# A change to a kernel

A Trainium2 kernel in raw Bass for eight cores. Each change is traced through the code before it is run; then its result is given, and at the end why.

## The inputs

From the reference program:

~~~python
kernel_name = 'mk_sandwich_d1_jaxref_2048_504ff4'
def setup_inputs(seed: int = 0):
    np.random.seed(seed)
    _w = jnp.asarray
    def _L0_attn_setup():
        import jax, jax.numpy as jnp
        import numpy as np
        NUM_HEADS = 16
        def _l2_normalize_complex(z):
            n = jnp.sqrt(jnp.sum(jnp.abs(z) ** 2, axis=-1, keepdims=True))
            return z / n
        key = jax.random.key(seed)
        k1, k2, k3, k4 = jax.random.split(key, 4)
        B, S, D = (4, 4096, 2048)
        scale = 1.0 / np.sqrt(D)
        return {'x': jax.random.normal(k1, (B, S, D), dtype=jnp.float32), 'W_q': jax.random.normal(k2, (D, D), dtype=jnp.float32) * scale, 'W_kv': jax.random.normal(k3, (D, D), dtype=jnp.float32) * scale, 'W_o': jax.random.normal(k4, (D, D), dtype=jnp.float32) * scale}
    _L0_attn_in = _L0_attn_setup()
    def _L0_ffn_setup():
        import jax, jax.numpy as jnp
        import numpy as np
        K = 2
        SCALING = 16.0 / 16.0
        key = jax.random.key(seed)
        ks = jax.random.split(key, 7)
        B, T, D, O, E, R = (2, 4096, 2048, 2048, 8, 16)
        return {'x': jax.random.normal(ks[0], (B, T, D), dtype=jnp.float32), 'W': jax.random.normal(ks[1], (O, D), dtype=jnp.float32) * (1.0 / np.sqrt(D)), 'b': jax.random.normal(ks[2], (O,), dtype=jnp.float32) * 0.02, 'lora_A': jax.random.normal(ks[3], (E, R, D), dtype=jnp.float32) * (1.0 / np.sqrt(D)), 'lora_B': jax.random.normal(ks[4], (E, O, R), dtype=jnp.float32) * 0.02, 'gate_w': jax.random.normal(ks[5], (E, D), dtype=jnp.float32) * 0.02, 'gate_b': jax.random.normal(ks[6], (E,), dtype=jnp.float32) * 0.02}
    _L0_ffn_in = _L0_ffn_setup()
    _d = {
        "L0_attn_x": _L0_attn_in["x"],
        "L0_attn_W_q": _L0_attn_in["W_q"],
        "L0_attn_W_kv": _L0_attn_in["W_kv"],
        "L0_attn_W_o": _L0_attn_in["W_o"],
        "L0_ffn_W": _L0_ffn_in["W"],
        "L0_ffn_b": _L0_ffn_in["b"],
        "L0_ffn_lora_A": _L0_ffn_in["lora_A"],
        "L0_ffn_lora_B": _L0_ffn_in["lora_B"],
        "L0_ffn_gate_w": _L0_ffn_in["gate_w"],
        "L0_ffn_gate_b": _L0_ffn_in["gate_b"],
    }
    _x0 = _d["L0_attn_x"]
    _d["L0_attn_x"] = jax.random.normal(jax.random.fold_in(jax.random.key(seed), 1), (8, 2048, 2048), dtype=_x0.dtype)
    del _x0
    return _d
~~~

## The kernel

This version passes the check below.

~~~python
import numpy as np
import ml_dtypes
import concourse.bass as bass
import concourse.mybir as mybir
from concourse.bass_utils import run_bass_kernel_spmd
F32 = mybir.dt.float32
BF16 = mybir.dt.bfloat16
AF = mybir.ActivationFunctionType
ALU = mybir.AluOpType
D = 2048
S = 2048
NT = 16
HD = 128
NCH = 16
NSET = 16
EPS = 1e-5
NCORES = 8
BF = ml_dtypes.bfloat16
def _host_consts():
    j = np.arange(HD)
    f = np.arange(64)
    ang = 2.0 * np.pi * (np.outer(f, j) % HD) / HD
    alt = np.where(j % 2 == 0, 1.0, -1.0)
    fwd = np.zeros((HD, HD))
    fwd[:64] = np.cos(ang) / 8.0
    fwd[64:] = -np.sin(ang) / 8.0
    fwd[0] = (1.0 + alt) / 16.0
    fwd[64] = (1.0 - alt) / 16.0
    inv = np.zeros((HD, HD))
    inv[:, :64] = np.cos(ang).T / 128.0
    inv[:, 64:] = -np.sin(ang).T / 128.0
    inv[:, 0] = (1.0 + alt) / 256.0
    inv[:, 64] = (1.0 - alt) / 256.0
    bones = np.zeros((HD, HD))
    bones[:64, :64] = 1.0
    bones[64:, 64:] = 1.0
    sgn = -np.ones((HD, 1), dtype=np.float32)
    sgn[0] = 1.0
    sgn[64] = 1.0
    return dict(phit=np.ascontiguousarray(fwd.T).astype(BF), psi=inv.astype(BF),
                bones=bones.astype(BF), ident=np.eye(HD).astype(BF), sgn=sgn)
def slot_of(s, b):
    return 2 * b + s if s < 2 else 8 + 4 * (s - 2) + b
SLOTS = [(i % 2, i // 2) for i in range(8)] + [(s, b) for s in range(2, NSET) for b in range(4)]
LAST = len(SLOTS) - 1
NPART = [8, 8, 8, 4]
def fold_w_at(s, a):
    if s < 3:
        return 8 * s + 4 * a
    if s < 11:
        return 24 + 16 * (s - 3) + 4 * a
    return 152 + 8 * (s - 11) + 4 * a
def fold_o_at(h):
    return 24 + 16 * (h // 2) + 8 + 4 * (h % 2)
FIRST_FOLDS = [4, 5, 6, 7, 0, 1, 2, 3, 4, 5, 6, 7, 4, 5, 6, 7]
NFOLD = 192
def fold_bank(n):
    return FIRST_FOLDS[n] if n < 16 else 4 + n % 3
def fold_before(n):
    for m in range(n - 1, -1, -1):
        if fold_bank(m) == fold_bank(n):
            return m
    return None
def by_dve(n):
    return n < 24 and n % 2 == 1
def copied_act(n):
    return n // 2 + 1 if n < 24 else n - 11
def copied_dve(n):
    return (n + 1) // 2
def raw_slot_w(s, a):
    return 2 * s + a if s < 2 else a
def raw_count_w(s):
    return 1 if s < 2 else s
def quarters(t):
    return [1, 0, 2, 3] if t == 15 else [0, 1, 2, 3]
def ybank(t, nn):
    return 2 * ((2 * t + nn // 2) % 4) + nn % 2
def fbank(t, nn):
    return 2 * ((2 * t + nn // 2) % 3) + nn % 2
def build_nc():
    nc = bass.Bass("TRN2", target_bir_lowering=False,
                   dynamic_dma_scratch_size=16384)
    xt_d = nc.dram_tensor("xt", [4, 128, 8192], F32, kind="ExternalInput")
    x_d = nc.dram_tensor("x", [S, D], F32, kind="ExternalInput")
    wq_d = nc.dram_tensor("wq", [D, D], F32, kind="ExternalInput")
    wkv_d = nc.dram_tensor("wkv", [D, D], F32, kind="ExternalInput")
    wot_d = nc.dram_tensor("wot", [D, D], F32, kind="ExternalInput")
    wt_d = nc.dram_tensor("wt", [D, D], F32, kind="ExternalInput")
    agw_d = nc.dram_tensor("agw", [128, NCH * 136], F32, kind="ExternalInput")
    bbt_d = nc.dram_tensor("bbt", [128, D], F32, kind="ExternalInput")
    bias_d = nc.dram_tensor("bias", [128, D], F32, kind="ExternalInput")
    gb_d = nc.dram_tensor("gb", [128, 8], F32, kind="ExternalInput")
    phit_d = nc.dram_tensor("phit", [HD, HD], BF16, kind="ExternalInput")
    psi_d = nc.dram_tensor("psi", [HD, HD], BF16, kind="ExternalInput")
    bones_d = nc.dram_tensor("bones", [HD, HD], BF16, kind="ExternalInput")
    ident_d = nc.dram_tensor("ident", [HD, HD], BF16, kind="ExternalInput")
    sgn_d = nc.dram_tensor("sgn", [HD, 1], F32, kind="ExternalInput")
    x1s_d = nc.dram_tensor("x1s", [S, D], BF16, kind="Internal")
    xns_d = nc.dram_tensor("xns", [NT, 128, D], BF16, kind="Internal")
    wos_d = nc.dram_tensor("wos", [128, 4 * 8192], BF16, kind="Internal")
    out_d = nc.dram_tensor("out", [S, D], F32, kind="ExternalOutput")
    XT = nc.alloc_sbuf_tensor("XT", [128, 32768], BF16)
    VH = nc.alloc_sbuf_tensor("VH", [128, 32768], BF16)
    WK = nc.alloc_sbuf_tensor("WK", [128, 39936], BF16)
    XTF = XT.bitcast(F32)
    WKF = WK.bitcast(F32)
    PHIT = nc.alloc_sbuf_tensor("PHIT", [HD, HD], BF16)
    PSI = nc.alloc_sbuf_tensor("PSI", [HD, HD], BF16)
    BONES = nc.alloc_sbuf_tensor("BONES", [HD, HD], BF16)
    IDENT = nc.alloc_sbuf_tensor("IDENT", [HD, HD], BF16)
    SM = nc.alloc_sbuf_tensor("SM", [128, 144], F32)
    RAW = [WK[:, i * 2048:(i + 1) * 2048] for i in range(4)]
    WF = [WK[:, 8192 + i * 4096:8192 + (i + 1) * 4096] for i in range(3)]
    KT = WK[:, 20480:24576]
    QT = WK[:, 24576:28672]
    KT2 = VH[:, 10 * 2048:12 * 2048]
    KC = WK[:, 28672:32768]
    SQ2 = [WK[:, 32768 + i * 1536:32768 + i * 1536 + 1024] for i in range(2)]
    SQS = [WK[:, 33792 + i * 1536:33792 + i * 1536 + 512] for i in range(2)]
    LNT = [WKF[:, 17920 + i * 512:17920 + (i + 1) * 512] for i in range(2)]
    INV = [WK[:, 37888 + i * 512:37888 + (i + 1) * 512] for i in range(2)]
    T1A = VH[:, 14 * 2048:16 * 2048]
    T1B = WK[:, 0:4096]
    STG = [VH[:, 12 * 2048:13 * 2048], VH[:, 13 * 2048:14 * 2048]]
    AGW = WK[:, 28672:30848]
    BBT = WK[:, 32896:34944]
    X = [WK[:, 32896:34944], WK[:, 34944:36992]]
    XN = WK[:, 36992:39040]
    XNF = WKF[:, 18496:19520]
    XB = [WK[:, 28672:30720], WK[:, 30848:32896]]
    XAS = [WK[:, 39040 + i * 128:39040 + (i + 1) * 128] for i in range(2)]
    XAST = [WK[:, 39296 + i * 128:39296 + (i + 1) * 128] for i in range(2)]
    BIAS = XTF[:, 2048:4096]
    X1R = [XT[:, 8192 + i * 2048:8192 + (i + 1) * 2048] for i in range(3)]
    Y = [XTF[:, 7168 + i * 2048:7168 + (i + 1) * 2048] for i in range(3)]
    def xb_index(t):
        return t - 13 if t >= 14 else t % 2
    def xb_uses(t):
        return 0 if t == 15 else 7 if t == 14 else t // 2
    def xpairs(t):
        n = [14336, 15424][t % 2]
        return WKF[:, n:n + 1024]
    def xb_index(t):
        return t % 2
    def xb_uses(t):
        return t // 2
    def xblocks(t):
        return XB[t % 2]
    def xn_rows(t):
        return X1R[2] if t == 0 else VH[:, t * 2048:(t + 1) * 2048]
    def xn(t, c):
        return xn_rows(t).rearrange("p (b n v) -> p b v n", b=8, v=2)[:, c // 2, c % 2, :]
    def wchunk(c, lo, hi):
        base = WK if c < 14 else XT
        off = c * 2048 if c < 14 else (c - 14) * 2048
        return base[:, off + lo:off + hi]
    SGN = SM[:, 0:1]
    EPSC = SM[:, 1:2]
    ZERO = SM[:, 2:3]
    SUM = [SM[:, 3 + i:4 + i] for i in range(2)]
    NMEAN = [SM[:, 5 + i:6 + i] for i in range(2)]
    ST = SM[:, 8:32]
    MV = SM[:, 32:34]
    LV = SM[:, 34:35]
    RS = SM[:, 35:36]
    NMR = SM[:, 36:37]
    ST3 = SM[:, 40:64]
    MV3 = SM[:, 64:66]
    LV3 = SM[:, 66:67]
    RS3 = SM[:, 67:68]
    GBB = SM[:, 72:80]
    LG = SM[:, 80:88]
    M8 = SM[:, 88:96]
    EX = SM[:, 96:104]
    W8 = SM[:, 104:112]
    NM1 = SM[:, 112:113]
    GS = SM[:, 113:114]
    GR = SM[:, 114:115]
    PS = nc.alloc_psum_tensor("PS", [128, 4096], F32)
    PSB = PS.bitcast(BF16)
    def bank(b, lo=0, hi=512):
        return PS[:, b * 512 + lo:b * 512 + hi]
    def spec(s):
        if s == 2:
            return KT2
        return KT if s % 2 == 0 else QT
    def spec_block(s, b):
        return spec(s).rearrange("p (r t) -> p r t", r=2)[:, :, b * 512:(b + 1) * 512]
    def sem(name):
        return nc.alloc_semaphore(name)
    d_phit, d_bones, d_sgn = sem("d_phit"), sem("d_bones"), sem("d_sgn")
    d_psi, d_ident, d_gb = sem("d_psi"), sem("d_ident"), sem("d_gb")
    d_raw = [sem("d_raw%d" % i) for i in range(4)]
    d_xt = [[sem("d_xt%d_%d" % (b, k)) for k in range(NPART[b])] for b in range(4)]
    d_stg = [[sem("d_stg%d%d" % (i, r)) for r in range(2)] for i in range(2)]
    d_wo = [sem("d_wo%d" % i) for i in range(4)]
    d_x = [sem("d_x%d" % i) for i in range(2)]
    d_w = [sem("d_w%d" % i) for i in range(16)]
    d_agw, d_bbt, d_bias = sem("d_agw"), sem("d_bbt"), sem("d_bias")
    d_x1s = [sem("d_x1s%d" % i) for i in range(2)]
    d_x1r = [sem("d_x1r%d" % i) for i in range(3)]
    d_xns = [sem("d_xns%d" % i) for i in range(2)]
    d_xn = [sem("d_xn%d" % i) for i in range(NT)]
    d_out = [sem("d_out%d" % i) for i in range(3)]
    d_fin = [sem("d_fin%d" % i) for i in range(4)]
    folded = sem("pe_folded")
    projected = sem("pe_projected")
    normed = sem("pe_normed")
    multiplied = sem("pe_multiplied")
    headed = sem("pe_headed")
    turned = sem("pe_turned")
    fed = sem("pe_fed")
    summed = sem("act_summed")
    copied_a = sem("act_copied")
    evacuated = sem("act_evacuated")
    logged = sem("act_logged")
    inverted = sem("act_inverted")
    rstd_y = sem("act_rstd_y")
    rstd_x = sem("act_rstd_x")
    rstd_f = sem("act_rstd_f")
    exped = sem("act_exped")
    turned_out = sem("act_turned_out")
    shifted = sem("act_shifted")
    eps_set = sem("dve_eps_set")
    centered = sem("dve_centered")
    copied_d = sem("dve_copied")
    squared = sem("dve_squared")
    scaled = sem("dve_scaled")
    scanned = sem("dve_scanned")
    qt_used = sem("dve_qt_used")
    vh_made = sem("dve_vh_made")
    var_y = sem("dve_var_y")
    x1_half = sem("dve_x1_half")
    var_x = sem("dve_var_x")
    xn_made = sem("dve_xn_made")
    turned_x = sem("dve_turned_x")
    maxed = sem("dve_maxed")
    gated = sem("dve_gated")
    added = sem("dve_added")
    var_f = sem("dve_var_f")
    nmr_made = sem("dve_nmr_made")
    finished = sem("dve_finished")
    def gpsimd_program(e):
        def load_w(s, a):
            i = raw_slot_w(s, a)
            if s == 2:
                e.wait_ge(folded, fold_w_at(0, a) + 4)
            elif s > 2:
                e.wait_ge(folded, fold_w_at(s - 1, a) + 4)
            src = wkv_d if s % 2 == 0 else wq_d
            h = 2 * (s // 2) + a
            e.dma_start(RAW[i], src.ap()[h * 128:(h + 1) * 128, :]).then_inc(d_raw[i], 16)
        def load_o(h):
            i = 2 + h % 2
            e.wait_ge(folded, fold_w_at(1, h) + 4 if h < 2 else fold_o_at(h - 2) + 4)
            e.dma_start(RAW[i], wot_d.ap()[h * 128:(h + 1) * 128, :]).then_inc(d_raw[i], 16)
        def load_xt(b):
            w = 8192 // NPART[b]
            for k in range(NPART[b]):
                e.dma_start(XT[:, b * 8192 + k * w:b * 8192 + (k + 1) * w],
                            xt_d.ap()[b, :, k * w:(k + 1) * w]).then_inc(d_xt[b][k], 16)
        def load_xn(t):
            e.wait_ge(d_xns[xb_index(t)], 64 * (xb_uses(t) + 1))
            e.dma_start(xn_rows(t), xns_d.ap()[t]).then_inc(d_xn[t], 16)
        for s in range(2):
            for a in range(2):
                load_w(s, a)
        load_xt(0)
        load_xt(1)
        load_w(2, 0)
        load_w(2, 1)
        load_xt(2)
        load_xt(3)
        load_w(3, 0)
        load_w(3, 1)
        load_o(0)
        load_o(1)
        for s, b in SLOTS[8:]:
            if b < 2 and s + 2 < NSET:
                load_w(s + 2, b)
            if b >= 2 and s <= 8:
                load_o(2 * (s - 2) + b)
        e.wait_ge(vh_made, 16)
        e.wait_ge(projected, LAST + 1)
        e.wait_ge(normed, LAST + 1)
        e.wait_ge(inverted, LAST + 1)
        for t in range(2):
            e.dma_start(X[t], x_d.ap()[t * 128:(t + 1) * 128, :]).then_inc(d_x[t], 16)
        for t in range(1, NT):
            if t < 15:
                e.dma_start(wchunk(t - 1, 0, 2048),
                            wt_d.ap()[(t - 1) * 128:t * 128, :]).then_inc(d_w[t - 1], 16)
            if t == 15:
                e.wait_ge(multiplied, 4 * 15 + 2)
                for c in (14, 15):
                    e.dma_start(wchunk(c, 0, 2048),
                                wt_d.ap()[c * 128:(c + 1) * 128, :]).then_inc(d_w[c], 16)
            if t + 1 < NT:
                u = t + 1
                e.wait_ge(d_x1s[u % 2], 16 * (u // 2))
                e.wait_ge(xn_made, u - 1)
                e.dma_start(X[u % 2], x_d.ap()[u * 128:(u + 1) * 128, :]).then_inc(d_x[u % 2], 16)
        e.wait_ge(multiplied, 64)
        load_xn(1)
        e.wait_ge(d_x1s[0], 16 * 8)
        e.wait_ge(xn_made, 15)
        e.dma_start(BBT, bbt_d.ap()).then_inc(d_bbt, 16)
        e.wait_ge(d_xns[0], 64 * 8)
        e.dma_start(AGW, agw_d.ap()).then_inc(d_agw, 16)
        for t in range(2, NT):
            load_xn(t)
    def sync_program(e):
        e.dma_start(PHIT[:, :], phit_d.ap()).then_inc(d_phit, 16)
        e.dma_start(BONES[:, :], bones_d.ap()).then_inc(d_bones, 16)
        e.wait_ge(d_xt[0][NPART[0] - 1], 16)
        e.dma_start(SGN, sgn_d.ap()).then_inc(d_sgn, 16)
        e.dma_start(PSI[:, :], psi_d.ap()).then_inc(d_psi, 16)
        e.dma_start(IDENT[:, :], ident_d.ap()).then_inc(d_ident, 16)
        e.dma_start(GBB, gb_d.ap()).then_inc(d_gb, 16)
        for h in range(16):
            p, a = h // 2, h % 2
            e.wait_ge(copied_a, copied_act(fold_o_at(h) + 3))
            dst = wos_d.ap().rearrange("q (n c i) -> q n c i", n=4, c=16)
            src = STG[a].rearrange("q (n i) -> q n i", n=4)
            for r in range(2):
                e.dma_start(dst[a * 64:(a + 1) * 64, :, 2 * p + r, :],
                            src[r * 64:(r + 1) * 64]).then_inc(d_stg[a][r], 16)
        for a in range(2):
            for r in range(2):
                e.wait_ge(d_stg[a][r], 16 * 8)
        for nn in range(4):
            e.wait_ge(projected, slot_of(15, nn) + 1)
            e.dma_start(XT[:, nn * 8192:(nn + 1) * 8192],
                        wos_d.ap()[:, nn * 8192:(nn + 1) * 8192]).then_inc(d_wo[nn], 16)
        def store_xn(t):
            e.wait_ge(turned_x, t + 1)
            for a in range(4):
                e.dma_start(xns_d.ap()[t].rearrange("(i q) (b a n) -> a i q b n", q=4, b=8, a=4)[a],
                            xblocks(t).rearrange("p (q b n) -> p q b n", q=4, b=8)[32 * a:32 * a + 32]).then_inc(d_xns[xb_index(t)], 16)
        def load_x1(t):
            e.wait_ge(d_x1s[t % 2], 16 * (t // 2 + 1))
            if t >= 3:
                e.wait_ge(finished, t - 2)
            e.dma_start(X1R[t % 3], x1s_d.ap()[t * 128:(t + 1) * 128, :]).then_inc(d_x1r[t % 3], 16)
        for t in range(NT):
            e.wait_ge(x1_half, 2 * t + 2)
            e.dma_start(x1s_d.ap()[t * 128:(t + 1) * 128, :], X[t % 2]).then_inc(d_x1s[t % 2], 16)
            store_xn(t)
        e.dma_start(BIAS, bias_d.ap()).then_inc(d_bias, 16)
        for k in range(2):
            load_x1(k)
        e.wait_ge(headed, 1)
        e.wait_ge(fed, 4)
        load_x1(2)
        for t in range(NT - 1):
            e.wait_ge(finished, t + 1)
            e.dma_start(out_d.ap()[t * 128:(t + 1) * 128, :], Y[t % 3]).then_inc(d_out[t % 3], 16)
            if t + 3 < NT:
                load_x1(t + 3)
        for ch in range(4):
            cs = slice(ch * 512, (ch + 1) * 512)
            e.wait_ge(finished, 16 + ch)
            e.dma_start(out_d.ap()[15 * 128:16 * 128, cs], Y[0][:, cs]).then_inc(d_fin[ch], 16)
        for k in range(3):
            e.wait_ge(d_out[k], 16 * 5)
        for ch in range(4):
            e.wait_ge(d_fin[ch], 16)
    def scalar_program(e):
        def sum_raw(s, a):
            i = raw_slot_w(s, a)
            e.wait_ge(d_raw[i], 16 * raw_count_w(s))
            k = 2 * s + a
            e.activation(RAW[i], RAW[i], AF.Identity, accum_out=SUM[k % 2]).then_inc(summed, 1)
        def copy_w(s, a, g):
            n = fold_w_at(s, a) + g
            e.wait_ge(folded, n + 1)
            if s >= 3 and g == 0:
                e.wait_ge(projected, slot_of(s - 3, 3) + 1)
            src = bank(fold_bank(n)).rearrange("p (c r f) -> p c r f", c=4, r=2)
            dst = WF[s % 3].rearrange("p (c r a f) -> p c r a f", c=16, r=2, a=2)[:, 4 * g:4 * g + 4, :, a, :]
            e.activation(dst, src, AF.Identity).then_inc(copied_a, 1)
        def copy_o(h, nn):
            n = fold_o_at(h) + nn
            e.wait_ge(folded, n + 1)
            if h >= 2 and nn == 0:
                for r in range(2):
                    e.wait_ge(d_stg[h % 2][r], 16 * (h // 2))
            e.activation(STG[h % 2][:, nn * 512:(nn + 1) * 512], bank(fold_bank(n)),
                         AF.Identity).then_inc(copied_a, 1)
        def evacuate(i):
            s, b = SLOTS[i]
            bk = 2 * (i % 2)
            e.wait_ge(projected, i + 1)
            if b == 0 and s >= 4 and s % 2 == 0:
                e.wait_ge(scanned, s // 2)
            if b == 0 and s >= 3 and s % 2 == 1:
                e.wait_ge(qt_used, s // 2)
            e.activation(spec_block(s, b), PS[:, bk * 512:(bk + 2) * 512].rearrange("p (r t) -> p r t", r=2),
                         AF.Identity).then_inc(evacuated, 1)
        def invert(i):
            e.wait_ge(normed, i + 1)
            e.activation(LNT[i % 2], bank(7), AF.Ln).then_inc(logged, 1)
            e.drain()
            if i >= 2:
                e.wait_ge(scaled, i - 1)
            e.activation(INV[i % 2], LNT[i % 2], AF.Exp, scale=-0.5).then_inc(inverted, 1)
        e.wait_ge(eps_set, 1)
        e.activation(LV, EPSC, AF.Ln)
        sum_raw(0, 0)
        for k in range(3):
            sum_raw((k + 1) // 2, (k + 1) % 2)
            for g in (0, 2):
                copy_w(k // 2, k % 2, g)
        for b in range(4):
            i0, i1 = 2 * b, 2 * b + 1
            if b >= 1:
                evacuate(i0 - 1)
            if b == 2:
                for g in (0, 2):
                    copy_w(2, 0, g)
                sum_raw(2, 1)
            if b == 0:
                for g in (0, 2):
                    copy_w(1, 1, g)
            else:
                invert(i0 - 2)
                if b == 2:
                    for g in (0, 2):
                        copy_w(2, 1, g)
                invert(i1 - 2)
            evacuate(i0)
            if b == 1:
                sum_raw(2, 0)
            if b == 3:
                sum_raw(3, 0)
                invert(i0)
        for i, (s, b) in enumerate(SLOTS):
            if s < 2:
                continue
            fold = b < 2 and s + 1 < NSET
            evacuate(i - 1)
            if b >= 2 and s <= 9:
                h = 2 * (s - 2) + b - 2
                copy_o(h, 0)
                copy_o(h, 1)
                if b == 3 and s + 2 < NSET:
                    sum_raw(s + 2, 0)
                copy_o(h, 2)
                invert(i - 1)
                copy_o(h, 3)
            elif fold and i == 8:
                copy_w(s + 1, b, 0)
                sum_raw(s + 1, 1)
                copy_w(s + 1, b, 1)
                copy_w(s + 1, b, 2)
                invert(i - 1)
                copy_w(s + 1, b, 3)
            elif fold:
                copy_w(s + 1, b, 0)
                copy_w(s + 1, b, 1)
                if b == 0:
                    sum_raw(s + 1, 1)
                copy_w(s + 1, b, 2)
                invert(i - 1)
                copy_w(s + 1, b, 3)
            else:
                if b == 3 and s + 2 < NSET:
                    sum_raw(s + 2, 0)
                invert(i - 1)
        evacuate(LAST)
        invert(LAST)
        for t in range(NT):
            e.wait_ge(var_y, t + 1)
            e.activation(LV, MV[:, 1:2], AF.Ln, bias=EPSC)
            e.drain()
            e.activation(RS, LV, AF.Exp, scale=-0.5).then_inc(rstd_y, 1)
            if t == 14:
                e.wait_ge(multiplied, 4 * 15 + 1)
                e.wait_ge(d_xns[0], 64)
                e.dma_start(xn_rows(0), xns_d.ap()[0]).then_inc(d_xn[0], 16)
            e.wait_ge(var_x, t + 1)
            e.activation(LV3, MV3[:, 1:2], AF.Ln, bias=EPSC)
            e.drain()
            e.activation(RS3, LV3, AF.Exp, scale=-0.5).then_inc(rstd_x, 1)
        def gate(t):
            e.wait_ge(maxed, t + 1)
            e.activation(EX, LG, AF.Exp, bias=NM1).then_inc(exped, 1)
        def turn(t):
            e.wait_ge(turned, t + 1)
            if t >= 2:
                e.wait_ge(fed, 4 * (t - 2) + 4)
            e.activation(XAST[t % 2], PSB[:, 7 * 1024:7 * 1024 + 128], AF.Identity).then_inc(turned_out, 1)
        def rstd(t):
            e.wait_ge(var_f, t + 1)
            e.activation(LV, MV[:, 1:2], AF.Ln, bias=EPSC)
            e.drain()
            e.activation(RS, LV, AF.Exp, scale=-0.5).then_inc(rstd_f, 1)
        gate(0)
        turn(0)
        for t in range(NT):
            if t + 1 < NT:
                gate(t + 1)
            rstd(t)
            if t + 1 < NT:
                turn(t + 1)
        e.wait_ge(nmr_made, 1)
        e.wait_ge(d_x1r[0], 16 * 6)
        for ch in range(1, 4):
            cs = slice(ch * 512, (ch + 1) * 512)
            e.activation(X1R[0][:, cs], X1R[0][:, cs], AF.Identity, bias=NMR).then_inc(shifted, 1)
    def vector_program(e):
        def center(s, a):
            i = raw_slot_w(s, a)
            k = 2 * s + a
            e.wait_ge(summed, k + 1)
            e.tensor_scalar_mul(NMEAN[k % 2], SUM[k % 2], -1.0 / D)
            e.drain()
            e.tensor_scalar(RAW[i], RAW[i], NMEAN[k % 2], None, ALU.add).then_inc(centered, 1)
        def copy_w(s, a, g):
            n = fold_w_at(s, a) + g
            e.wait_ge(folded, n + 1)
            src = bank(fold_bank(n)).rearrange("p (c r f) -> p c r f", c=4, r=2)
            dst = WF[s % 3].rearrange("p (c r a f) -> p c r a f", c=16, r=2, a=2)[:, 4 * g:4 * g + 4, :, a, :]
            e.tensor_copy(dst, src).then_inc(copied_d, 1)
        def square(i):
            s, b = SLOTS[i]
            src = spec_block(s, b)
            sq = SQ2[i % 2]
            e.wait_ge(evacuated, i + 1)
            if i >= 2:
                e.wait_ge(normed, i - 1)
            e.tensor_mul(sq.rearrange("p (r t) -> p r t", r=2), src, src)
            e.drain()
            e.tensor_add(SQS[i % 2], sq[:, 0:512], sq[:, 512:1024]).then_inc(squared, 1)
        def normalize(i):
            t = spec_block(*SLOTS[i])
            inv = INV[i % 2][:, None, :].broadcast_to([128, 2, 512])
            e.wait_ge(inverted, i + 1)
            e.tensor_mul(t, t, inv).then_inc(scaled, 1)
            e.drain()
        def scan(p, r):
            part = slice(r * 2048, (r + 1) * 2048)
            op = e.tensor_tensor_scan(KC[:, part], spec(2 * p)[:, part], ZERO.broadcast_to([128, 2048]),
                                      0.0, ALU.add, ALU.add)
            if r == 1:
                op.then_inc(scanned, 1)
                e.drain()
        def product_re(p):
            t1 = T1A if p < 7 else T1B
            lo, hi = t1[:, 0:2048], t1[:, 2048:4096]
            e.tensor_mul(t1, QT, KC)
            e.drain()
            if p == 0:
                e.wait_ge(d_sgn, 16)
            if p == 6:
                for a in range(2):
                    for r in range(2):
                        e.wait_ge(d_stg[a][r], 16 * 8)
            e.tensor_scalar(hi, hi, SGN, None, ALU.mult)
            e.drain()
            e.tensor_add(VH[:, 2 * p * 2048:(2 * p + 1) * 2048], lo, hi).then_inc(vh_made, 1)
            e.drain()
        def product_im(p):
            t1 = T1A if p < 7 else T1B
            lo, hi = t1[:, 0:2048], t1[:, 2048:4096]
            e.tensor_mul(lo, QT[:, 0:2048], KC[:, 2048:4096])
            e.tensor_mul(hi, QT[:, 2048:4096], KC[:, 0:2048]).then_inc(qt_used, 1)
            e.drain()
            e.tensor_add(VH[:, (2 * p + 1) * 2048:(2 * p + 2) * 2048], lo, hi).then_inc(vh_made, 1)
            e.drain()
        e.memset(ZERO, 0.0)
        e.memset(EPSC, EPS).then_inc(eps_set, 1)
        center(0, 0)
        for k in range(3):
            center((k + 1) // 2, (k + 1) % 2)
            for g in (1, 3):
                copy_w(k // 2, k % 2, g)
        for b in range(4):
            i0, i1 = 2 * b, 2 * b + 1
            if b >= 1:
                square(i0 - 1)
            if b == 2:
                for g in (1, 3):
                    copy_w(2, 0, g)
                center(2, 1)
            if b == 0:
                for g in (1, 3):
                    copy_w(1, 1, g)
            else:
                normalize(i0 - 2)
                if b == 2:
                    for g in (1, 3):
                        copy_w(2, 1, g)
                normalize(i1 - 2)
            square(i0)
            if b == 1:
                center(2, 0)
            if b == 3:
                center(3, 0)
        for i, (s, b) in enumerate(SLOTS):
            if s < 2:
                continue
            square(i - 1)
            normalize(i - 2)
            if b == 0 and s + 1 < NSET:
                center(s + 1, 1)
            if b == 3 and s + 2 < NSET:
                center(s + 2, 0)
            if i == 8:
                scan(0, 0)
            elif i == 9:
                scan(0, 1)
            elif i == 10:
                product_re(0)
            elif i == 11:
                product_im(0)
            elif b == 1 and s % 2 == 1:
                scan(s // 2, 0)
            elif b == 2 and s % 2 == 1:
                scan(s // 2, 1)
            elif b == 1:
                product_re(s // 2 - 1)
            elif b == 2:
                product_im(s // 2 - 1)
        square(LAST)
        normalize(LAST - 1)
        normalize(LAST)
        product_re(7)
        product_im(7)
        for t in range(NT):
            x = X[t % 2]
            for k, nn in enumerate(quarters(t)):
                e.wait_ge(multiplied, 4 * t + k + 1)
                e.bn_stats(ST[:, 6 * nn:6 * nn + 6], bank(ybank(t, nn)))
            e.drain()
            e.bn_aggr(MV, ST).then_inc(var_y, 1)
            e.wait_ge(rstd_y, t + 1)
            e.scalar_tensor_tensor(NMR, MV[:, 0:1], -1.0, RS, ALU.mult, ALU.mult)
            e.drain()
            e.wait_ge(d_x[t % 2], 16 * (t // 2 + 1))
            e.tensor_scalar(x, x, NMR, None, ALU.add)
            e.drain()
            for half in range(2):
                b0 = ybank(t, 2 * half)
                hs = slice(half * 1024, (half + 1) * 1024)
                e.scalar_tensor_tensor(x[:, hs], PS[:, b0 * 512:(b0 + 2) * 512], RS, x[:, hs],
                                       ALU.mult, ALU.add).then_inc(x1_half, 1)
            e.drain()
            for ch in range(4):
                e.bn_stats(ST3[:, 6 * ch:6 * ch + 6], x[:, ch * 512:(ch + 1) * 512])
            e.drain()
            e.bn_aggr(MV3, ST3).then_inc(var_x, 1)
            e.wait_ge(rstd_x, t + 1)
            e.tensor_scalar(XN, x, MV3[:, 0:1], RS3, ALU.subtract, ALU.mult).then_inc(xn_made, 1)
            if t >= 2:
                e.wait_ge(d_xns[xb_index(t)], 64 * xb_uses(t))
            e.drain()
            e.transpose(xpairs(t), XNF).then_inc(turned_x, 1)
        def gate(t):
            e.wait_ge(headed, t + 1)
            if t == 0:
                e.wait_ge(d_gb, 16)
            e.tensor_add(LG, bank(6, 128, 136), GBB)
            e.drain()
            e.max(M8, LG)
            e.drain()
            e.tensor_scalar_mul(NM1, M8[:, 0:1], -1.0).then_inc(maxed, 1)
            e.wait_ge(exped, t + 1)
            e.scalar_tensor_tensor(W8, LG, M8[:, 1:2], EX, ALU.is_ge, ALU.mult, accum_out=GS)
            e.drain()
            e.reciprocal(GR, GS)
            e.drain()
            if t >= 2:
                e.wait_ge(turned, t - 1)
            e.scalar_tensor_tensor(XAS[t % 2].rearrange("p (a b) -> p a b", a=8),
                                   bank(6, 0, 128).rearrange("p (a b) -> p a b", a=8), GR,
                                   W8[:, :, None].broadcast_to([128, 8, 16]), ALU.mult,
                                   ALU.mult).then_inc(gated, 1)
        def add_bias(t, half):
            b0 = fbank(t, 2 * half)
            y = Y[t % 3][:, half * 1024:(half + 1) * 1024]
            e.wait_ge(fed, 4 * t + 2 * half + 2)
            if t == 0:
                e.wait_ge(d_bias, 16)
            if t >= 3:
                e.wait_ge(d_out[t % 3], 16 * (t // 3))
            e.tensor_add(y, PS[:, b0 * 512:(b0 + 2) * 512],
                         BIAS[:, half * 1024:(half + 1) * 1024]).then_inc(added, 1)
            e.drain()
            for k in range(2):
                ch = 2 * half + k
                e.bn_stats(ST[:, 6 * ch:6 * ch + 6], y[:, k * 512:(k + 1) * 512])
        def finish(t):
            y, x1 = Y[t % 3], X1R[t % 3]
            e.drain()
            e.bn_aggr(MV, ST).then_inc(var_f, 1)
            e.wait_ge(rstd_f, t + 1)
            e.scalar_tensor_tensor(NMR, MV[:, 0:1], -1.0, RS, ALU.mult, ALU.mult)
            e.drain()
            e.wait_ge(d_x1r[t % 3], 16 * (t // 3 + 1))
            e.tensor_scalar(x1, x1, NMR, None, ALU.add)
            e.drain()
            e.scalar_tensor_tensor(y, y, RS, x1, ALU.mult, ALU.add).then_inc(finished, 1)
        gate(0)
        for t in range(NT - 1):
            add_bias(t, 0)
            gate(t + 1)
            add_bias(t, 1)
            finish(t)
        add_bias(15, 0)
        y, x1 = Y[0], X1R[0]
        for ch in (2, 3):
            cs = slice(ch * 512, (ch + 1) * 512)
            e.wait_ge(fed, 4 * 15 + ch + 1)
            e.tensor_add(y[:, cs], bank(fbank(15, ch)), BIAS[:, cs])
            e.drain()
            e.bn_stats(ST[:, 6 * ch:6 * ch + 6], y[:, cs])
        e.drain()
        e.bn_aggr(MV, ST).then_inc(var_f, 1)
        e.wait_ge(rstd_f, 16)
        e.scalar_tensor_tensor(NMR, MV[:, 0:1], -1.0, RS, ALU.mult, ALU.mult).then_inc(nmr_made, 1)
        e.drain()
        e.wait_ge(d_x1r[0], 16 * 6)
        e.tensor_scalar(x1[:, 0:512], x1[:, 0:512], NMR, None, ALU.add)
        e.drain()
        for ch in range(4):
            cs = slice(ch * 512, (ch + 1) * 512)
            if ch > 0:
                e.wait_ge(shifted, ch)
            e.scalar_tensor_tensor(y[:, cs], y[:, cs], RS, x1[:, cs], ALU.mult, ALU.add).then_inc(finished, 1)
    def tensor_program(e):
        def free_fold_bank(n):
            m = fold_before(n)
            if m is None:
                return
            if by_dve(m):
                e.wait_ge(copied_d, copied_dve(m))
            else:
                e.wait_ge(copied_a, copied_act(m))
        def fold_w(s, a, g):
            n = fold_w_at(s, a) + g
            i = raw_slot_w(s, a)
            b = fold_bank(n)
            if g == 0:
                e.wait_ge(centered, 2 * s + a + 1)
            free_fold_bank(n)
            for k in range(4):
                c = 4 * g + k
                op = e.matmul(bank(b, k * 128, (k + 1) * 128), RAW[i][:, c * 128:(c + 1) * 128],
                              PHIT[:, :], start=True, stop=True)
            op.then_inc(folded, 1)
        def fold_o(h, nn):
            n = fold_o_at(h) + nn
            i = 2 + h % 2
            if nn == 0:
                e.wait_ge(d_raw[i], 16 * (2 + h // 2))
            if h == 0 and nn == 0:
                e.wait_ge(d_psi, 16)
            free_fold_bank(n)
            e.matmul(bank(fold_bank(n)), PSI[:, :], RAW[i][:, nn * 512:(nn + 1) * 512],
                     start=True, stop=True).then_inc(folded, 1)
        def spin(b, count):
            for _ in range(count):
                e.matmul(bank(b, 0, 128), PHIT[:, :], PHIT[:, :], start=True, stop=True)
        def project(i, r, c):
            s, b = SLOTS[i]
            op = e.matmul(bank(2 * (i % 2) + r), WF[s % 3][:, c * 256 + r * 128:c * 256 + (r + 1) * 128],
                          XT[:, b * 8192 + c * 512:b * 8192 + (c + 1) * 512],
                          start=(c == 0), stop=(c == NCH - 1))
            if (r, c) == (1, NCH - 1):
                op.then_inc(projected, 1)
        def begin_slot(i):
            s, b = SLOTS[i]
            if b == 0:
                n = fold_w_at(s, 1) + 3
                if by_dve(n):
                    e.wait_ge(copied_a, copied_act(n - 1))
                    e.wait_ge(copied_d, copied_dve(n))
                else:
                    e.wait_ge(copied_a, copied_act(n))
            if i >= 2:
                e.wait_ge(evacuated, i - 1)
        def part(i, k):
            b = SLOTS[i][1]
            m = NCH // NPART[b]
            if k == 0:
                begin_slot(i)
            if i % 2 == 0:
                e.wait_ge(d_xt[b][k], 16)
            for c in range(k * m, (k + 1) * m):
                for r in range(2):
                    project(i, r, c)
        def norm(i):
            e.wait_ge(squared, i + 1)
            if i == 0:
                e.wait_ge(d_bones, 16)
                e.wait_ge(copied_d, copied_dve(15))
            else:
                e.wait_ge(logged, i)
            e.matmul(bank(7), BONES[:, :], SQS[i % 2], start=True, stop=True).then_inc(normed, 1)
        e.wait_ge(d_phit, 16)
        spin(0, 128)
        for k in range(3):
            for g in range(4):
                fold_w(k // 2, k % 2, g)
            if k == 0:
                spin(0, 36)
            if k == 1:
                e.wait_ge(copied_a, copied_act(0))
                spin(4, 36)
        for b in range(4):
            i0, i1 = 2 * b, 2 * b + 1
            n = NPART[b]
            lag = 3 if b == 0 else 1
            if b == 2:
                for g in range(4):
                    fold_w(2, 0, g)
            for k in range(n):
                part(i0, k)
                if b == 0 and k == 1:
                    for g in range(4):
                        fold_w(1, 1, g)
                if b >= 1 and k == 0:
                    norm(i0 - 2)
                if k >= lag:
                    part(i1, k - lag)
                if b >= 1 and k == n // 2 - 1:
                    norm(i1 - 2)
                if b == 2 and k == 2:
                    for g in range(4):
                        fold_w(2, 1, g)
            for k in range(n - lag, n):
                part(i1, k)
            if b == 3:
                norm(i0)
        for i, (s, b) in enumerate(SLOTS):
            if s < 2:
                continue
            begin_slot(i)
            fold = b < 2 and s + 1 < NSET
            first, step = (14, 5) if i == 8 else (4, 8)
            for r in range(2):
                for c in range(NCH):
                    project(i, r, c)
                    done = r * NCH + c + 1
                    g = (done - first) // step
                    at_fold = done == first + step * g and 0 <= g < 4
                    if fold and at_fold:
                        fold_w(s + 1, b, g)
                    if b >= 2 and s <= 9 and at_fold:
                        fold_o(2 * (s - 2) + b - 2, g)
                    if done == 24:
                        norm(i - 1)
        def multiply(t, nn, chunks):
            bk = ybank(t, nn)
            for c in chunks:
                op = e.matmul(bank(bk), VH[:, c * 2048 + t * 128:c * 2048 + (t + 1) * 128],
                              XT[:, nn * 8192 + c * 512:nn * 8192 + (c + 1) * 512],
                              start=(c == 0), stop=(c == NCH - 1))
            if c == NCH - 1:
                op.then_inc(multiplied, 1)
        e.wait_ge(evacuated, LAST)
        e.wait_ge(d_wo[0], 16)
        e.wait_ge(vh_made, 14)
        multiply(0, 0, range(14))
        norm(LAST)
        e.wait_ge(d_wo[1], 16)
        multiply(0, 1, range(14))
        e.wait_ge(evacuated, LAST + 1)
        e.wait_ge(d_wo[2], 16)
        multiply(0, 2, range(14))
        e.wait_ge(copied_a, copied_act(NFOLD - 1))
        multiply(1, 0, range(14))
        e.wait_ge(d_wo[3], 16)
        multiply(0, 3, range(14))
        e.wait_ge(vh_made, 15)
        multiply(0, 0, [14])
        e.wait_ge(vh_made, 16)
        multiply(0, 0, [15])
        for nn in range(1, 4):
            multiply(0, nn, [14, 15])
        for t in range(1, NT):
            for k, nn in enumerate(quarters(t)):
                u = 2 * t + nn // 2
                if u >= 4 and k % 2 == 0:
                    e.wait_ge(x1_half, u - 3)
                if t == 1 and nn == 0:
                    multiply(1, 0, [14, 15])
                else:
                    multiply(t, nn, range(NCH))
                if t == 1 and nn == 1:
                    e.wait_ge(logged, LAST + 1)
        def head(t):
            if t == 0:
                e.wait_ge(d_agw, 16)
                e.wait_ge(x1_half, 32)
            else:
                e.wait_ge(gated, t)
            e.wait_ge(d_xn[t], 16)
            for c in range(NCH):
                op = e.matmul(bank(6, 0, 136), xn(t, c),
                              AGW[:, c * 136:(c + 1) * 136], start=(c == 0), stop=(c == NCH - 1))
            op.then_inc(headed, 1)
        def turn(t):
            e.wait_ge(gated, t + 1)
            if t == 0:
                e.wait_ge(d_ident, 16)
            if t >= 2:
                e.wait_ge(turned_out, t)
            e.transpose(PSB[:, 7 * 1024:7 * 1024 + 128], XAS[t % 2], IDENT[:, :]).then_inc(turned, 1)
        def feed(t, nn, lo=0, hi=NCH):
            u = 2 * t + nn // 2
            if nn == 0:
                e.wait_ge(d_xn[t], 16)
            if nn % 2 == 0 and lo == 0:
                if u < 3:
                    e.wait_ge(x1_half, 29 + u)
                else:
                    e.wait_ge(added, u - 2)
            for c in range(lo, hi):
                if t == 0 and nn == 0:
                    e.wait_ge(d_w[c], 16)
                e.matmul(bank(fbank(t, nn)), xn(t, c),
                         wchunk(c, nn * 512, (nn + 1) * 512), start=(c == 0), stop=False)
        def feed_low(t, nn):
            if nn == 0:
                e.wait_ge(turned_out, t + 1)
            if t == 0 and nn == 0:
                e.wait_ge(d_bbt, 16)
            e.matmul(bank(fbank(t, nn)), XAST[t % 2], BBT[:, nn * 512:(nn + 1) * 512],
                     start=False, stop=True).then_inc(fed, 1)
        feed(0, 0, 0, 14)
        feed(0, 1, 0, 14)
        feed(0, 0, 14, 16)
        feed(0, 1, 14, 16)
        feed(0, 2)
        feed(0, 3)
        head(0)
        feed(1, 0)
        turn(0)
        feed(1, 1)
        for nn in range(4):
            feed_low(0, nn)
        head(1)
        feed(1, 2)
        turn(1)
        feed(1, 3)
        for nn in range(4):
            feed_low(1, nn)
        head(2)
        for t in range(2, NT):
            for half in range(2):
                feed(t, 2 * half)
                if half == 0:
                    turn(t)
                feed(t, 2 * half + 1)
                feed_low(t, 2 * half)
                feed_low(t, 2 * half + 1)
                if half == 0 and t + 1 < NT:
                    head(t + 1)
    with nc.Block("main") as blk:
        @blk.sync
        def _(e):
            sync_program(e)
        @blk.gpsimd
        def _(e):
            gpsimd_program(e)
        @blk.scalar
        def _(e):
            scalar_program(e)
        @blk.vector
        def _(e):
            vector_program(e)
        @blk.tensor
        def _(e):
            tensor_program(e)
    return nc
_cached = {}
def _get_nc():
    if "nc" not in _cached:
        _cached["nc"] = build_nc()
    return _cached["nc"]
def by_blocks(w):
    return w.reshape(4, 8, 32, 2, -1).transpose(1, 3, 2, 0, 4).reshape(D, -1)
def make_in_maps(inputs):
    cs = _host_consts()
    W_q = np.asarray(inputs["L0_attn_W_q"], dtype=np.float32)
    W_kv = np.asarray(inputs["L0_attn_W_kv"], dtype=np.float32)
    W_o = np.asarray(inputs["L0_attn_W_o"], dtype=np.float32)
    W = np.asarray(inputs["L0_ffn_W"], dtype=np.float32)
    b = np.asarray(inputs["L0_ffn_b"], dtype=np.float32)
    lA = np.asarray(inputs["L0_ffn_lora_A"], dtype=np.float32)
    lB = np.asarray(inputs["L0_ffn_lora_B"], dtype=np.float32)
    gw = np.asarray(inputs["L0_ffn_gate_w"], dtype=np.float32)
    gb = np.asarray(inputs["L0_ffn_gate_b"], dtype=np.float32)
    x = np.asarray(inputs["L0_attn_x"], dtype=np.float32)
    wot = np.ascontiguousarray(W_o.T)
    wt = np.ascontiguousarray(by_blocks(W.T))
    A_allT = lA.reshape(128, D).T
    comb = np.concatenate([by_blocks(A_allT).reshape(NCH, 128, 128),
                           by_blocks(gw.T).reshape(NCH, 128, 8)], axis=2)
    agw = np.ascontiguousarray(comb.transpose(1, 0, 2)).reshape(128, NCH * 136)
    bbt = np.ascontiguousarray(lB.transpose(0, 2, 1)).reshape(128, D)
    bias = np.ascontiguousarray(np.broadcast_to(b[None, :], (128, D)))
    gbb = np.ascontiguousarray(np.broadcast_to(gb[None, :], (128, 8)))
    shared = dict(wq=np.ascontiguousarray(W_q), wkv=np.ascontiguousarray(W_kv),
                  wot=wot, wt=wt, agw=agw, bbt=bbt, bias=bias, gb=gbb, **cs)
    in_maps = []
    for core in range(NCORES):
        m = dict(shared)
        m["x"] = np.ascontiguousarray(x[core])
        m["xt"] = np.ascontiguousarray(
            x[core].reshape(4, 512, NCH, 128).transpose(0, 3, 2, 1)).reshape(4, 128, 8192)
        in_maps.append(m)
    return in_maps
def kernel(**inputs):
    nc = _get_nc()
    in_maps = make_in_maps(inputs)
    res = run_bass_kernel_spmd(nc, in_maps, core_ids=list(range(NCORES)))
    out = np.stack([np.asarray(r["out"], dtype=np.float32)
                    for r in res.results], axis=0)
    return out
~~~

## The check

Each version is built for the chip and then run in the instruction-level simulator with its race detector on. The run must end, and the outputs must be finite and agree with the reference within bounds. A version can fail by a data race, a semaphore race, a deadlock, NaN or inf, wrong values, a read of memory that it has not written, or a refusal by the build. The simulator fills memory that was never written with NaN and refuses most reads of bytes that still belong to an earlier tile. The race detector takes semaphore waits and drains, with what follows from them, as order. Queue order serves between TensorE's matmuls and transposes, except in the row-tile case below; on another engine it does not order a compute instruction's write after an earlier compute instruction's read, whatever the distance. It also counts as data races, when nothing orders them, two engines on one PSUM bank and 32-partition quadrant, reads included; two matmuls from different row tiles of one tiling mode into one bank and quadrant; and two Pool instructions in which different Q7 cores both read or both write the same 16 partitions, the cores being counted from each operand's start partition. A wait on an engine's compute instruction covers its earlier compute instructions. Most reads of SBUF or PSUM bytes last written under another tensor's name are refused, padding included.

## Change 1, to the kernel above

~~~diff
--- before.py
+++ after.py
@@ -127,6 +127,7 @@
     X = [WK[:, 32896:34944], WK[:, 34944:36992]]
     XN = WK[:, 36992:39040]
     XNF = WKF[:, 18496:19520]
+    AGV = VH[:, 0:16384].rearrange("p (r n) -> p r n", r=8)[:, :, 0:272]
     XB = [WK[:, 28672:30720], WK[:, 30848:32896]]
     XAS = [WK[:, 39040 + i * 128:39040 + (i + 1) * 128] for i in range(2)]
     XAST = [WK[:, 39296 + i * 128:39296 + (i + 1) * 128] for i in range(2)]
@@ -218,6 +219,7 @@
     rstd_y = sem("act_rstd_y")
     rstd_x = sem("act_rstd_x")
     rstd_f = sem("act_rstd_f")
+    agw_home = sem("act_agw_home")
     exped = sem("act_exped")
     turned_out = sem("act_turned_out")
     shifted = sem("act_shifted")
@@ -300,14 +302,19 @@
                 e.wait_ge(d_x1s[u % 2], 16 * (u // 2))
                 e.wait_ge(xn_made, u - 1)
                 e.dma_start(X[u % 2], x_d.ap()[u * 128:(u + 1) * 128, :]).then_inc(d_x[u % 2], 16)
+            if t == 10:
+                e.wait_ge(multiplied, 4 * 2 + 4)
+                e.dma_start(AGV, agw_d.ap().rearrange("p (r n) -> p r n", r=8)).then_inc(d_agw, 16)
         e.wait_ge(multiplied, 64)
         load_xn(1)
         e.wait_ge(d_x1s[0], 16 * 8)
         e.wait_ge(xn_made, 15)
         e.dma_start(BBT, bbt_d.ap()).then_inc(d_bbt, 16)
-        e.wait_ge(d_xns[0], 64 * 8)
-        e.dma_start(AGW, agw_d.ap()).then_inc(d_agw, 16)
         for t in range(2, NT):
+            if t == 2:
+                e.wait_ge(d_bias, 16)
+            if t >= 4:
+                e.wait_ge(headed, t - 2)
             load_xn(t)
     def sync_program(e):
         e.dma_start(PHIT[:, :], phit_d.ap()).then_inc(d_phit, 16)
@@ -495,6 +502,9 @@
             e.activation(LV, MV[:, 1:2], AF.Ln, bias=EPSC)
             e.drain()
             e.activation(RS, LV, AF.Exp, scale=-0.5).then_inc(rstd_f, 1)
+        e.wait_ge(d_agw, 16)
+        e.wait_ge(d_xns[0], 64 * 8)
+        e.activation(AGW.rearrange("p (r n) -> p r n", r=8), AGV, AF.Identity).then_inc(agw_home, 1)
         gate(0)
         turn(0)
         for t in range(NT):
@@ -896,10 +906,12 @@
                 e.wait_ge(x1_half, 32)
             else:
                 e.wait_ge(gated, t)
+                e.wait_ge(agw_home, 1)
             e.wait_ge(d_xn[t], 16)
             for c in range(NCH):
                 op = e.matmul(bank(6, 0, 136), xn(t, c),
-                              AGW[:, c * 136:(c + 1) * 136], start=(c == 0), stop=(c == NCH - 1))
+                              AGV[:, c // 2, (c % 2) * 136:(c % 2 + 1) * 136] if t == 0
+                              else AGW[:, c * 136:(c + 1) * 136], start=(c == 0), stop=(c == NCH - 1))
             op.then_inc(headed, 1)
         def turn(t):
             e.wait_ge(gated, t + 1)
~~~

### Trace

1. The diff, in order.
- `AGV` is a new view: VH columns 0:16384 split into r=8 rows of 2048, the first 272 columns of each.
- New semaphore `agw_home`.
- In the Pool loop at `t == 10`: wait `multiplied` 12, then the agw DMA into `AGV`, incrementing `d_agw` by 16.
- After the loop, the old `d_xns[0]` wait and the DMA into `AGW` go. The `load_xn` loop gains a `d_bias` wait at t=2 and `headed >= t - 2` for t>=4.
- ScalarE, before `gate(0)`: waits `d_agw` and `d_xns[0]` 512, then copies `AGV` to `AGW`, incrementing `agw_home`.
- `head`: t=0 reads `AGV`; later t wait `agw_home` and read `AGW`.

2. Shapes. `agw_d` is [128, 2176], and 2176/8 = 272, so source and destination are both [128, 8, 272]. Chunk c sits in row c//2 at (c%2)*136, which is what `head(0)` reads: c=0 gives row 0 0:136, c=7 gives row 3 136:272, c=15 gives row 7 136:272. The DMA casts F32 to BF16 from the Pool queue; the Trainium skill's DMA page allows casts there only. The ScalarE copy goes SBUF to SBUF with 2176 elements on both sides, which is legal.

3. Does the agw DMA destroy VH data the output projection still needs? `multiply(t, nn)` reads `VH[:, c * 2048 + t * 128:c * 2048 + (t + 1) * 128]`. `AGV` row r is columns 0..271 of chunk r, used by t=0 (0:128), t=1 (128:256) and t=2 (256:384). `multiplied` gains 4 per t: t=0 ends at 4, t=1 at 8, t=2 at 12. The wait is 4*2+4 = 12. The Trainium skill's TensorE page says matmuls complete in program order, so 12 covers all three; t=3 starts at column 384. VectorE's writes to these chunks come before the Pool program's earlier `vh_made` 16. That part is ordered.

4. Does moving AGW's writer to ScalarE collide with XB[0]? AGW is WK 28672:30848. XB[0] is 28672:30720 and `xpairs(0)` is WKF 14336:15360, the same bytes. Tiles 0, 2, ..., 14 each add 64 to `d_xns[0]`, so 512 means all eight stores have read the block, and each store follows its transpose. XB[1] starts at 30848, and `wchunk(13)` ends at 28672. Neither overlaps.

5. Who else writes the `AGV` bytes while they are needed? `xn_rows(t)` is `VH[:, t * 2048:(t + 1) * 2048]` for t>=1. So `load_xn(1)` writes VH 2048:4096, and `AGV` row 1 is VH 2048:2320. In the same way `load_xn(2)` covers row 2 (4096:4368), `load_xn(3)` row 3 (6144:6416), up to `load_xn(7)` over row 7. Row 0 is never covered, since tile 0 goes to `X1R[2]`.

6. Is `load_xn(1)` held back until `AGV` has been used? Its lines are
`e.wait_ge(multiplied, 64)`
`load_xn(1)`
with, inside, `e.wait_ge(d_xns[xb_index(t)], 64 * (xb_uses(t) + 1))`, that is `d_xns[1] >= 64`. The readers of row 1 are `head(0)` at c=2 and c=3, and the ScalarE copy. `head(0)` comes after `feed(0, 0)` through `feed(0, 3)` and waits `x1_half` 32 and `d_xn[0]`. The matmul that brings `multiplied` to 64 comes before all of these on TensorE, so 64 says nothing about `head(0)`. The ScalarE copy follows ScalarE's t=15 rstd work and `d_xns[0]` 512, i.e. tile 14's store; `multiplied` 64 and tile 1's store do not imply it. Nothing orders the overwrite after either read.

7. Is the overwrite even ordered after the agw DMA's own write? That DMA and `load_xn(1)` both leave from the Pool queue. Between them the Pool waits on `d_x1s`, `xn_made`, `multiplied` and `d_xns[1]`; none waits `d_agw`. The only waiters on `d_agw` are ScalarE before the copy and TensorE in `head(0)`, neither of which feeds back into a wait passed by `load_xn(1)`. The Trainium skill's DMA page says two DMAs on one engine or queue are not ordered without the completion semaphore. No wait on `d_agw` orders the two writes to VH 2048:2320.

8. Do the added waits cover tiles 2 and 3? t=2 waits `d_bias` 16, which follows the sync engine's issue of the last stores in `store_xn(15)`; it says nothing about `head(0)` or the copy. t=3 has no new wait. t=4 waits `headed` 2, and `head(1)` waits `agw_home`, so from tile 4 on both readers are finished. Tiles 1, 2 and 3 stay uncovered, over rows 1, 2 and 3.

9. On real timing, what happens? `load_xn(1)` is issued close to the end of the multiply phase. `head(0)` comes after 64 feed matmuls of tile 0, and `load_xn(1)` through `load_xn(3)` have short queues ahead of them. The load probably lands first, so chunks c=2 and 3 of the gate and LoRA weights would then be normalized activations. That also gives wrong values, but the unordered pair exists on any schedule.

10. Could a hang come first? `load_xn(4)` needs `headed` 2; `head(1)` needs `gated` 1, `agw_home` and `d_xn[1]`, and none of these needs tile 4. For general t, `head(t-2)` is issued during `feed(t-3)`, ahead of every use of `d_xn[t]`. `d_bias` is issued after sync's `store_xn(15)`, which needs only `turned_x` 16. ScalarE's copy needs `d_agw`, issued at t=10 of the Pool loop, and tile 14's store. No cycle appears, so the run reaches the overlap.

11. Semaphores: `d_agw` has one increment and `agw_home` one; neither can be met by two different sources.

12. Weighing. The capacity, indices, cast and ordering against multiply hold up. The overlap of `AGV` rows 1, 2 and 3 with `load_xn(1..3)` is unordered against `head(0)`'s reads and the ScalarE copy. The missing order does not depend on the schedule, so the race detector should report it; wrong values rank second as its consequence. The forecast is a data race on VH.

Verdict before the run: it fails with a data race (chance of passing: 3 in 100).

### Result

The version failed with a data race.

~~~text
RaceCondition: Single-core race (core 0)
READ(VH) without proper synchronization with prior op WRITE(VH) that updates d_xn1 to 16, but this READ only waited on d_xn1 >= 0. The prior op is SDMA packets on SWDGE queue 0 (qPoolDynamic) engines 0,1,2,3,4,5,6,7,8,9,10,11,12,13,14,15 (#109 on engine 0).
Prior Instruction I-508 :  PL DMACopy out=[dt.bfloat16@VH_set+2048:[[32768, 128], [1, 2048]]] in=[dt.bfloat16@xns_set+262144:[[2048, 128], [1, 2048]]] queue=qPoolDynamic mode=Copy oob_is_err=True cce_op=AluOpType.bypass single_packet=False ant_dge_precooked=False  update:S[d_xn1]+=16
Current Instruction I-1627 : ACT Activation out=[dt.bfloat16@WK_set+28672:[[39936, 128], [1, 2176]]] in=[dt.bfloat16@VH_set:[[32768, 128], [2048, 8], [1, 272]], 0, 1, 0] func=ActivationFunctionType.Identity  update:S[act_agw_home]++1
~~~

## Trying a fix

Step 6 found this fault. I-508 is `load_xn(1)`, Pool's write of VH+2048 for `d_xn1`; I-1627 is ScalarE's copy, whose `AGV` row 1 begins there. Pool needs `headed` 1 and `agw_home` 1 before that load; tiles 2 and 3, named in step 8, follow it.

~~~diff
--- before.py
+++ after.py
@@ -307,4 +307,6 @@
                 e.dma_start(AGV, agw_d.ap().rearrange("p (r n) -> p r n", r=8)).then_inc(d_agw, 16)
         e.wait_ge(multiplied, 64)
+        e.wait_ge(headed, 1)
+        e.wait_ge(agw_home, 1)
         load_xn(1)
         e.wait_ge(d_x1s[0], 16 * 8)
~~~

Both readers of `AGV` finish before any load over rows 1 to 3, and both waited on `d_agw`, so the write pair is ordered too. The risk is a deadlock, but `head(0)` needs only `d_agw`, `x1_half` 32 and tile 0, and the copy needs tile 14's store; neither needs `load_xn(1)` or BBT. A second fault hidden behind the first is the smaller remaining risk. Chance of passing: 93 in 100.

The patched version passed the check.

The run confirms that the waits close the reported pair and cause no deadlock; the patched version was not run on a chip. It cures the fault. It gives up the overlap of tile 1's load with tile 0's feeds, and also holds the BBT load, which could go before the new waits. The forecast's "needs only" is false: `head(0)` also follows the feeds' waits, up to `d_w[15]`, which Pool meets earlier.

## Why change 1 failed

The rule is the checker's: conflicting accesses that run on different engines or DMA queues, as here, need a chain of waits or drains. Before the change, VH blocks had no reader between the multiply phase and their reload, so `multiplied` 64 was enough; the gate weights went straight to `AGW`.

A chip could be harmed: the engines run independently and the load's bytes can replace gate and LoRA weights that `head(0)` and the copy still need. Wrong output there is likely, not run.

The trace in hindsight. Steps 5 and 6 decided it, and they hold: the block overlap, then the missing wait. Step 10 says `head(t-2)` is "issued during `feed(t-3)`". The code issues `head(t + 1)` inside the loop of t, so this is right only from t=5 on; `head(2)` precedes the loop. It also names one head too late: `headed >= t - 2` is met once `head(t-3)` is done, so `load_xn(4)` needs `head(1)`, as the step itself says first, and not `head(2)`. The step's conclusion that no cycle appears stands.

The result settles that the copy against `load_xn(1)` is reported first. No run reported step 7's pair, the agw DMA's write and that of `load_xn(1)`. In the patched version both new waits follow `d_agw`, so this pair is ordered too.

To carry over. When a new view is laid over a buffer whose blocks are reloaded later, list every later write to those blocks and find, for each, the waits, direct or through a chain, that follow the view's last reader on every engine that reads it; waits that cover only earlier readers of the buffer do not count.
